# A change to a kernel

A Trainium2 kernel in raw Bass. Each change is traced through the code before it is run; then its result is given, and at the end why.

## The inputs

From the reference program:

~~~python
kernel_name = 'mk_seq_postln_d1_jaxref_r4_95c1f3'
~~~

The reference program's inputs, by name, type and shape:

~~~text
L0_attn_x: float32 [8, 1024, 256]
L0_attn_w_q: float32 [256, 256]
L0_attn_s_q: float32 []
L0_attn_b_q: float32 [256]
L0_attn_w_k: float32 [256, 256]
L0_attn_s_k: float32 []
L0_attn_b_k: float32 [256]
L0_attn_w_v: float32 [256, 256]
L0_attn_s_v: float32 []
L0_attn_b_v: float32 [256]
L0_attn_w_o: float32 [256, 256]
L0_attn_s_o: float32 []
L0_attn_b_o: float32 [256]
L0_ffn_w_gate: float32 [704, 256]
L0_ffn_w_up: float32 [704, 256]
L0_ffn_w_down: float32 [256, 704]
~~~

## The kernel

This version passes the check below. Parts that the changes do not touch are left out, as marked.

~~~python
import itertools
import math
from contextlib import ExitStack
from dataclasses import dataclass
from typing import Callable
import concourse.bass as bass
from concourse import mybir
F32 = mybir.dt.float32
F32R = mybir.dt.float32r
BF16 = mybir.dt.bfloat16
ALU = mybir.AluOpType
ACT = mybir.ActivationFunctionType
AX = mybir.AxisListType
P = 128
BANK = 512
NB, S, H = 8, 1024, 256
T = NB * S
NH, D = 16, 16
I = 704
BLK = 16
HC = H // P
GH = 4
NG = NH // GH
AV = 32
GP = GH // 2
HALF = P // 2
PARTS_Q = (0, 0, 1)
PARTS_K = (0, 1, 0)
SLOTS = len(PARTS_Q)
DV = D + 1
# ... lines 31 to 37 left out
PAIRS = 3
LOADS = 16 * 4 * SLOTS
NGR = NB * NG
READY = NGR - NG - 1
QH = S // BANK
# ... lines 43 to 55 left out
PRODUCTS = ((0, 0), (0, 1), (1, 0))
# ... lines 57 to 65 left out
class At:
    def __init__(self, r, k, unroll):
        self.r, self.k, self.u = r, k, unroll
    def plus(self, d):
        return At(self.r, self.k + d, self.u)
# ... lines 71 to 78 left out
    def ok(self, n):
        return self.r is not None or 0 <= self.k < n
# ... lines 81 to 89 left out
def wait(eng, sem, n):
    if isinstance(n, int):
        if n > 0:
            eng.wait_ge(sem, n)
    else:
        assert n.min_val > 0
        eng.wait_ge(sem, n)
class Chain:
    def __init__(self, eng, sem, per_step, i):
        self.eng, self.sem, self.n, self.per, self.i = eng, sem, 0, per_step, i
# ... lines 100 to 107 left out
def max_column(u):
    half, pair, t = max_tile_at(u)
    return (half * GP + pair) * (S // P) + t
class MaximaOut:
    def __init__(self, turned_rows, mrow, turned, parted, arrived):
        self.turned_rows, self.mrow, self.turned, self.parted, self.arrived = turned_rows, mrow, turned, parted, arrived
    def turn(self, nc, dve, negmax, i):
        wait(dve, self.parted, i.lin(2))
        nc.vector.transpose(self.turned_rows[:, :], negmax[:, i.slot(RING)]).then_inc(self.turned, 1)
    def part(self, nc, pool, i):
        pool.wait_ge(self.turned, i.lin(1, 1))
        wait(pool, self.arrived, i.lin(ARRIVED))
        nc.gpsimd.tensor_copy(self.mrow[:, 0], self.turned_rows[:, :]).then_inc(self.parted, 1)
        pool.wait_ge(self.parted, i.lin(2, 1))
        nc.gpsimd.tensor_tensor(self.mrow[:, 1], self.turned_rows[:, :], self.mrow[:, 0].bitcast(F32),
                                ALU.subtract).then_inc(self.parted, 1)
    def into_stack(self, sp, qs, i):
        sp.wait_ge(self.parted, i.lin(2, 2))
        for part in range(2):
            rows = qs[KR + part:P:HALF, i.slot(RING)].bitcast(F32).rearrange("a j (t b q) -> a (j t) b q", b=P // BQ,
                                                                             q=BQ)
            for b in range(P // BQ):
                sp.dma_start(rows[:, :, b, :], self.mrow[b * BQ:(b + 1) * BQ, part].bitcast(F32)
                             ).then_inc(self.arrived, 16)
def build(nc, x, w_q, s_q, b_q, w_k, s_k, b_k, w_v, s_v, b_v, w_o, s_o, b_o, w_gate, w_up, w_down, out):
    x_tok = x.rearrange("b s h -> (b s) h")
    out_tok = out.rearrange("b s h -> (b s) h")
    qk_dram = nc.dram_tensor("qk_parts", [2, 2, NB, H, S], F32, kind="Internal").ap()
# ... lines 136 to 148 stand in the diff
        amax_w = sb("amax_w", [P, 3, 8 * H // BLK])
        rcp_w = sb("rcp_w", [P, 3, 8 * H // BLK])
        numbers = sb("numbers", [P, 5])
        qs = sb("qs", [P, RING, GP, S], F32R)
        ks = sb("ks", [P, RING, GP, S], F32R)
        stack_in = [sem(f"stack_in{j}") for j in range(RING)]
        negmax = sb("negmax", [P, RING, MU])
        halfmax = sb("halfmax", [P, 2, QH, MU])
        turned_rows = sb("turned_rows", [P, MU])
        mrow = sb("mrow", [P, 2, MU], F32R)
        craw = sb("craw", [P, QH, BANK])
        sums = sb("sums", [GH * SB, QH, BANK // SB])
        maxima_out = MaximaOut(turned_rows, mrow, sem("mrow_turned"), sem("mrow_parted"), sem("mrow_in"))
        qk_stored = [sem(f"qk_stored{j}") for j in range(2)]
        craw_ready = sem("craw_ready")
        craw_stored = [sem(f"craw_stored{j}") for j in range(QH)]
        rden_ready = sem("rden_ready")
        rden_stored = sem("rden_stored")
        pair_in = [sem(f"pair_in{j}") for j in range(PAIRS)]
        passing_stored = sem("passing_stored")
        weights_in = [sem(f"weights_in{j}") for j in range(4)]
        qk_consts_in = [sem(f"qk_consts_in{j}") for j in range(2)]
# ... lines 171 to 174 left out
        wt_psum = sem("wt_psum")
        wt_ready = sem("wt_ready")
        wt_split = sem("wt_split")
        scales_done = sem("scales_done")
        with ExitStack() as inner:
# ... lines 180 to 190 stand in the diff
        room = sb("room", [P, PR * GH * BANK])
# ... lines 192 to 205 stand in the diff
            def _(sp):
                first.sync(sp)
                second.sync(sp)
                third.sync(sp, range(TILES_RUN))
            @block.gpsimd
# ... lines 211 to 222 left out
                second.scalar(act)
                third.scalar(act, range(FILL, TILES_RUN))
            @block.vector
            def _(dve):
# ... lines 227 to 233 stand in the diff
    TJ = C // P
    MAX_FROM = S // C + 3
    MAX_PER = 4
    TURN = MAX_FROM + MU // MAX_PER
# ... lines 238 to 241 left out
    MX, QK, VV = 2, 4, 6
    w_nat = (vals[:, LAST:].rearrange("p t h d -> p (t h d)")[:, 0:4 * HC * H]
             .rearrange("p (m c h) -> p m c h", m=4, c=HC))
    xh = qs[:, 2].rearrange("p j n -> p (j n)").rearrange("p (s c n) -> p s c n", s=2, c=HC)
    wqk = sb("wqk", [P, 2, 2, HC, H], F32R)
    xin = sb("xin", [P, 2, TJ, H])
    wv = sb("wv", [P, 2, HC, H], F32R)
# ... lines 249 to 271 left out
    def w_bank(m):
        return (MX, MX + 1, VV, MX)[m]
# ... lines 274 to 297 left out
    def sync(sp):
        def load_weights(m):
            sp.dma_start(w_nat[:, m], ws[m].rearrange("(c p) i -> p c i", p=P)).then_inc(weights_in[m], 16)
# ... lines 301 to 315 left out
        def stage_weights(job):
# ... lines 317 to 322 left out
            dst = staged(job).rearrange("p (c i) -> p c i", c=src.shape[1])
            sp.dma_start(dst, src).then_inc(stage_in, 16)
        for i in chunks():
# ... lines 326 to 329 left out
            for m in range(4):
                sp.wait_ge(qk_split, i.lin(4, m + 1))
                half = qk_dram[m // 2].rearrange("t b (c p) n -> b c p t n", p=P)
                half = half[bass.ds(i.turn(2, 1), 1), m % 2, :, :, i.slot(2) * C:(i.slot(2) + 1) * C]
# ... lines 334 to 353 left out
        for half in range(2):
# ... lines 355 to 360 left out
    def tensor(pe):
        def weights_by_input(m):
# ... lines 363 to 365 left out
            for c in range(HC):
                for o in range(HC):
                    last = nc.tensor.transpose(ps[:, w_bank(m), c * H + o * P:c * H + (o + 1) * P],
                                               w_nat[:, m, o, c * P:(c + 1) * P], ident[:, :])
            last.then_inc(wT_psum, 1)
        def transpose_x(i):
            pe.wait_ge(x_in[i.slot(2)], i.turn(2, 16, 16))
            wait(pe, x_split, i.lin(1))
            for c in range(HC):
                for j in range(TJ):
                    last = nc.tensor.transpose(ps[:, c, j * P:(j + 1) * P],
                                               xin[:, i.slot(2), j, c * P:(c + 1) * P], ident[:, :])
            last.then_inc(xT_psum, 1)
        def max_unit(i, k):
# ... lines 380 to 382 left out
            group, t, pair, bank = unit_at(u)
            if u % MU == 0:
                pe.wait_ge(stack_in[group], LOADS)
            wait(pe, max_read, u)
            for half in range(2):
                rows = slice(half * HALF, half * HALF + KR)
                last = nc.tensor.matmul(ps[:, MX + half, :], qs[rows, group, pair, t * P:(t + 1) * P],
                                        ks[rows, group, pair, bank * BANK:(bank + 1) * BANK],
                                        start=True, stop=True)
            last.then_inc(max_psum, 1)
        def queries_and_keys(i, m):
            wait(pe, qk_float, i.lin(4, m - 1))
            for n, (a, b) in enumerate(PROJECTED):
# ... lines 396 to 398 left out
                for c in range(HC):
                    last = nc.tensor.matmul(ps[:, QK + m % 2, :], wqk[:, a, m // 2, c, (m % 2) * P:(m % 2 + 1) * P],
                                            x_half[:, i.slot(2), c, :], start=n == 0 and c == 0,
                                            stop=n == len(PROJECTED) - 1 and c == HC - 1)
            last.then_inc(qk_psum, 1)
        def values(i, j):
            if j % 2 == 0:
                wait(pe, v_ready, i.lin(2, j // 2 - 1))
            for n, (a, b) in enumerate(PRODUCTS):
                x_half = xl if a else xh
                for c in range(HC):
                    last = nc.tensor.matmul(ps[:, VV + j // 2, (j % 2) * H:(j % 2 + 1) * H],
                                            x_half[:, i.slot(2), c, j * P:(j + 1) * P], wv[:, b, c, :],
                                            start=n == 0 and c == 0, stop=n == len(PRODUCTS) - 1 and c == HC - 1)
            if j % 2 == 1:
                last.then_inc(v_psum, 1)
# ... lines 415 to 450 left out
    def scalar(act):
        def copy_x(i):
            act.wait_ge(xT_psum, i.lin(1, 1))
            if i.plus(2).ok(NCH):
                load_chunk(act, i.plus(2))
            wait(act, v_psum, i.lin(2, -2))
# ... lines 457 to 463 stand in the diff
            act.wait_ge(qk_psum, i.lin(4, m + 1))
            wait(act, qk_split, i.lin(4, m - 1))
            nc.scalar.activation(qf[:, m % 2], ps[:, QK + m % 2, :], ACT.Identity,
                                 bias=b_col[:, m // 2, m % 2:m % 2 + 1],
                                 scale=s_all[:, m // 2:m // 2 + 1])
            nc.scalar.activation(parts[:, i.slot(2), m, 0], ps[:, QK + m % 2, :], ACT.Identity,
                                 bias=b_col[:, m // 2, m % 2:m % 2 + 1],
                                 scale=s_all[:, m // 2:m // 2 + 1]).then_inc(qk_float, 1)
# ... lines 472 to 475 left out
        for i in chunks():
# ... lines 477 to 480 left out
            wait(act, qk_stored[i.slot(2)], i.turn(2, 64))
            if i.k == 0:
                act.wait_ge(qk_consts_in[0], 32)
            copy_qk(i, 0)
            copy_qk(i, 1)
            if i.k == 0:
                copy_x(i.plus(1))
                act.wait_ge(qk_consts_in[1], 32)
            copy_qk(i, 2)
            copy_qk(i, 3)
    def vector(dve):
        def take_max(i, k):
            u = units(i)[k]
            if u is not None:
                group, t, pair, bank = unit_at(u)
                dve.wait_ge(max_psum, u + 1)
                both = halfmax[:, group, bank].rearrange("p (a n) -> p a n", a=2)
                nc.vector.tensor_reduce(both[:, :, pair * (S // P) + t:pair * (S // P) + t + 1], ps[:, MX:MX + 2, :],
# ... lines 499 to 503 left out
            nc.vector.tensor_tensor(whole, first, second, ALU.min).then_inc(max_whole, 1)
        def split_x(i):
            dve.wait_ge(xh_ready, i.lin(1, 1))
            nc.vector.tensor_tensor(xl[:, i.slot(2)], ps[:, 0:2, :], xh[:, i.slot(2)].bitcast(F32),
# ... lines 508 to 514 stand in the diff
            p = parts[:, i.slot(2), m]
            dve.wait_ge(qk_float, i.lin(4, m + 1))
            nc.vector.tensor_tensor(p[:, 1], qf[:, m % 2], p[:, 0].bitcast(F32),
                                    ALU.subtract).then_inc(qk_split, 1)
        def weight_scales(which):
# ... lines 520 to 524 left out
            if piece < 2:
                if piece == 0:
                    dve.wait_ge(stage_in, 16 * (job + 1))
                blocks = slice(piece * nb // 2, (piece + 1) * nb // 2)
                nc.vector.tensor_reduce(amax_w[0:np_, job, blocks], w[:, blocks], AX.X, ALU.max,
                                        apply_absolute_value=True).then_inc(scales_done, 1)
                return
            dve.wait_ge(scales_done, 4 * job + 2)
            nc.vector.tensor_scalar(amax_w[0:np_, job, 0:nb], amax_w[0:np_, job, 0:nb], 1.0 / 6.0, 1e-12,
                                    ALU.mult, ALU.max).then_inc(scales_done, 1)
            dve.wait_ge(scales_done, 4 * job + 3)
            nc.vector.reciprocal(rcp_w[0:np_, job, 0:nb], amax_w[0:np_, job, 0:nb]).then_inc(scales_done, 1)
        def values(i, n):
            dve.wait_ge(v_psum, i.lin(2, n + 1))
            for j in (2 * n, 2 * n + 1):
                last = nc.vector.scalar_tensor_tensor(
                    out=vals[:, i.k * TJ + j, :, 0:D],
                    in0=ps[:, VV + n, (j % 2) * H:(j % 2 + 1) * H].rearrange("p (h d) -> p h d", d=D),
                    scalar=s_all[:, 2:3], in1=b_row[:, 0].rearrange("p (h d) -> p h d", d=D),
                    op0=ALU.mult, op1=ALU.add)
            last.then_inc(v_ready, 1)
        split_weights(0)
        split_x(At(None, 0, 2))
        split_weights(1)
        split_weights(2)
        for i in chunks():
            if i.k == TURN:
# ... lines 552 to 557 stand in the diff
            take_max(i, 1)
            split_qk(i, 1)
            if i.k == 0:
                split_x(i.plus(1))
                dve.wait_ge(vo_consts_in, 64)
# ... lines 563 to 577 left out
def ffn_weight_jobs(wgu, wd):
    np_ = wgu.shape[0]
    return [(wgu[:, 0].rearrange("p j (n e) -> p (j n) e", e=BLK), np_, 8 * H // BLK),
            (wgu[:, 1].rearrange("p j (n e) -> p (j n) e", e=BLK), np_, 8 * H // BLK),
            (wd[:, :, :].rearrange("p c (n e) -> p (c n) e", e=BLK), P, HC * I // BLK)]
def invert_sums(nc, dve, i, sums, craw_stored, rden_ready):
    for qh in range(QH):
        dve.wait_ge(craw_stored[qh], i.lin(32, 32))
    nc.vector.reciprocal(sums[:, :, :], sums[:, :, :]).then_inc(rden_ready, 1)
def store_rden(sp, i, rden_dram, sums, rden_ready, rden_stored):
    sp.wait_ge(rden_ready, i.lin(1, 1))
    n = i.lin(1)
# ... lines 590 to 609 stand in the diff
    part = (PARTS_Q, PARTS_K)[side][j]
    for half in range(2):
        src = groups[part, bass.ds(i.lin(1), 1), half].rearrange("x d j n -> (x d) j n")
        at = half * HALF + j * D
        eng.dma_start(stack[at:at + D, n].bitcast(F32), src).then_inc(stack_in[n], 16)
def load_stacks(eng, i, qk_dram, qs, ks, stack_in):
    for side, stack in enumerate((qs, ks)):
        for j in range(len(PARTS_Q)):
# ... lines 618 to 624 stand in the diff
    SRING = 3
    MX, SC, PV = 0, 4, 7
    WB = I // 8
    FQ_PER_GROUP = 6
    FQ_STEPS = 6 * (2 * len(MIDS) + 5)
# ... lines 630 to 638 left out
    passing_in = sem("passing_in")
    passing_ready = sem("passing_ready")
# ... lines 641 to 644 left out
    BARE = (NGR - 1) * ST - AHEAD
    BARE_BANKS = (0, 2, 3, 4)
    WT = 5
# ... lines 648 to 668 left out
    def blocks():
        tile, quarter, last = 0, 0, GH * (BARE + 1)
# ... lines 671 to 718 left out
    def sync(sp):
        projections_done(sp)
        def store(i, qh):
            sp.wait_ge(craw_ready, i.lin(QH, qh + 1))
            n = i.lin(1)
            sp.dma_start(ctx_dram[bass.ds(n % NG, 1), :, bass.ds((n // NG) * S + qh * BANK, BANK)]
                         .rearrange("a p n -> (a p) n"), craw[:, qh]).then_inc(craw_stored[qh], 16)
            if qh == 0:
                wait(sp, rden_stored, i.lin(16 * QH))
            sp.dma_start(sums[:, qh], craw[D:P:AV, qh, :].rearrange("h (s n) -> h s n", s=SB)
                         ).then_inc(craw_stored[qh], 16)
        def load_passing(p):
            done = (p // (NG) + 1) * NG
# ... lines 732 to 743 stand in the diff
                load_stacks(sp, i.plus(2), qk_dram, qs, ks, stack_in)
            if i.k == 0:
                for j in range(2):
                    sp.dma_start(wgu[:, j], ffn_ws[j].rearrange("(j p) h -> p j h", p=WB)).then_inc(ffn_w_in[j], 16)
                sp.dma_start(wd[:, :, :], ffn_ws[2].rearrange("(c p) i -> p c i", p=P)).then_inc(ffn_w_in[2], 16)
            if i.plus(-1).ok(NGR):
                store_rden(sp, i.plus(-1), rden_dram, sums, rden_ready, rden_stored)
            if i.plus(-NG - 1).ok(READY):
                store_passing(i.k - NG - 1)
            if i.ok(NGR):
                store(i, 0)
            if i.plus(-NG).ok(READY):
                load_passing(i.k - NG)
# ... lines 757 to 765 stand in the diff
        def max_bank(i, u, bank):
            if u == 0 and bank == 0:
                pe.wait_ge(stack_in[i.slot(RING)], i.turn(RING, LOADS, LOADS))
            if max_number(i, u, bank) >= 4:
                pe.wait_ge(max_read, reads_done[max_number(i, u, bank) - 4])
            half, pair, t = max_tile_at(u)
            rows = slice(half * HALF, half * HALF + KR)
            nc.tensor.matmul(ps[:, MX + max_number(i, u, bank) % 4, :],
                             qs[rows, i.slot(RING), pair, t * P:(t + 1) * P],
                             ks[rows, i.slot(RING), pair, bank * BANK:(bank + 1) * BANK],
                             start=True, stop=True).then_inc(max_psum, 1)
        def score_tile(i, s, n):
# ... lines 778 to 780 left out
            wait(pe, prob_ready, i.lin(ST * GH, scores_due(i, s, n)))
            ended = number(i, s) // KT - 1
            if 0 <= ended < TURNS and number(i, s) * GH + n == turn_tile(ended):
                pe.wait_ge(craw_ready, ended + 1)
# ... lines 785 to 789 left out
            qh, kt = divmod(s, KT)
            pair, half = divmod(score_order(i, s)[n], 2)
# ... lines 792 to 803 left out
        def values(step, quarters):
            i, s = step_at(step)
            qh, kt = divmod(s, KT)
            cols = slice(quarters.start * QUARTER, quarters.stop * QUARTER)
            if quarters.start == 0:
                pe.wait_ge(prob_ready, i.lin(ST * GH, (s + 1) * GH))
                if kt == 0 and row(i, s) > 0:
                    if row(i, s) <= TURNS:
                        pe.wait_ge(prob_ready, turn_tile(row(i, s) - 1) - SRING + 1)
                    else:
                        wait(pe, craw_ready, i.lin(QH, qh))
                if i.k == 0 and s == 0:
                    pe.wait_ge(v_ready, 2 * (T // BANK))
            for h in range(GH):
                last = nc.tensor.matmul(ps[h * AV:h * AV + DV, value_banks[row(i, s)], cols],
# ... lines 819 to 821 left out
            if quarters.stop == GH:
                last.then_inc(pv_done, 1)
        def weights_across(n):
# ... lines 825 to 830 left out
            if piece == 0:
                wait(pe, wt_split, u)
            for j in range(4 * piece, 4 * piece + 4):
                last = nc.tensor.transpose(ps[:, WT + j // 4, (j % 4) * WB:(j % 4 + 1) * WB],
                                           wgu[:, m, j, c * P:(c + 1) * P], ident[0:WB, 0:WB])
            if piece == PIECES - 1:
                last.then_inc(wt_psum, 1)
# ... lines 838 to 855 left out
        for half in range(2):
            values(NGR * ST - 1, range(2 * half, 2 * half + 2))
    def scalar(act):
# ... lines 859 to 869 left out
        for i in groups():
            for s in range(ST):
                j, t = (i.plus(1), 0) if s == ST - 1 else (i, s + 1)
                before, qh = (i, s // KT - 1) if s else (i.plus(-1), QH - 1)
# ... lines 874 to 886 left out
    def vector(dve):
        def take_max(i, u, halves):
            column, at = max_column(u), MX + max_number(i, u, 0) % 4
            if len(halves) > 1:
                dve.wait_ge(max_psum, max_number(i, u, QH - 1) + 1)
# ... lines 892 to 898 left out
        def whole_max(i):
# ... lines 900 to 902 left out
            dve.wait_ge(max_read, reads_done[max_number(i, MU - 1, QH - 1)])
            nc.vector.tensor_tensor(whole, first, second, ALU.min).then_inc(max_whole, 1)
        def weights_across(u):
# ... lines 906 to 908 left out
            high, low = (wguT[:, part, c, m * I:(m + 1) * I].rearrange("p (b n) -> p b n", b=2)
                         for part in range(2))
            nc.vector.tensor_copy(high, across).then_inc(wt_ready, 1)
            dve.wait_ge(wt_ready, u + 1)
            nc.vector.tensor_tensor(low, across, high.bitcast(F32), ALU.subtract).then_inc(wt_split, 1)
# ... lines 914 to 935 left out
    def gpsimd(pool):
# ... lines 937 to 944 left out
        def pass_pair(p):
            pool.wait_ge(passing_in, 80 * (p + 1))
            nc.gpsimd.tensor_tensor(passing[:, 0], passing[:, 0], passing[:, 2],
                                    ALU.mult).then_inc(passing_ready, 1)
# ... lines 949 to 954 stand in the diff
            nc.gpsimd.tensor_tensor(sums[:, :, :], sums[:, :, :],
                                    numbers[:, 4:5].unsqueeze(2).to_broadcast([P, QH, BANK // SB]),
                                    ALU.pow).then_inc(rden_ready, 1)
        def next_maxima():
            if group[0] >= 2:
                invert(At(None, group[0] - 2, RING))
            maxima_out.part(nc, pool, At(None, group[0], RING))
            group[0] += 1
            if 0 <= group[0] - 2 - NG < READY:
# ... lines 964 to 966 left out
        pool.wait_ge(scales_done, 12)
        for job in range(3):
            pool.wait_ge(ffn_w_in[job], 16)
        for job, half in itertools.product(range(3), range(2)):
# ... lines 971 to 975 left out
            rcp = rcp_w[0:np_, job, blocks].unsqueeze(2).to_broadcast([np_, nb, BLK])
# ... lines 977 to 980 left out
            for m, (mid, gain) in enumerate(MIDS):
                dst = mag if m == 0 else tmp
# ... lines 983 to 993 left out
def feed_buffers(sb):
    IC = (I + P - 1) // P
# ... lines 996 to 1006 left out
    hg = sb("hg", [P, I])
    hq = sb("hq", [P, I])
    hT = sb("hT", [P, IC, P])
    fin = sb("fin", [P, 2, H])
# ... lines 1011 to 1017 stand in the diff
    U = 7
    NBX, NBH = H // BLK, I // BLK
    RDEN_IN, RDEN_OUT = 6, 8
    RAW = 2 * READY
    def takes(room):
        taken = [0]
        def take(*shape):
            at = taken[0]
            taken[0] = at + math.prod(shape)
            part = room[:, at:taken[0]]
            return part if len(shape) == 1 else part.rearrange("p (a b) -> p a b", a=shape[0])
# ... lines 1029 to 1047 left out
    sems = {name: sem(name) for name in names}
# ... lines 1049 to 1051 left out
    def due(eng, name, n):
        wait(eng, sems[name], min(n, NT) if isinstance(n, int) else n)
    def each(ks):
        return (At(None, k, U) for k in ks)
    def sync(sp, ks):
        def load(t):
            p = t.k // 2
# ... lines 1059 to 1080 stand in the diff
                    due(sp, "fin_ready", t.lin(1, 1))
                else:
                    sp.wait_ge(sems["last_ready"], 1)
                sp.dma_start(out_tok[bass.ds(t.lin(P), P), :], fin[:, t.slot(2)]
                             ).then_inc(stored[t.slot(2)], 16)
        for j in range(2):
            sp.wait_ge(stored[j], 16 * (NT // 2))
    def part_of(t, c):
        return slice(0, P) if c < IC - 1 else slice(t.slot(2) * HALF, (t.slot(2) + 1) * HALF)
    def across(t, c):
        if c < IC - 1:
            return slice(0, P), slice(c * P, (c + 1) * P)
        return slice(0, part_of(t, c).stop), slice(I - part_of(t, c).stop, I)
    def tensor(pe, ks, cs=range(HC)):
        def output_projection(t):
            pair, half = t.k // 2, t.k % 2
            if 0 in cs:
                if t.k < RAW:
                    pe.wait_ge(pair_in[pair % PAIRS], pair_loads(pair))
# ... lines 1100 to 1108 stand in the diff
            due(pe, "xqT_ready", t.lin(1, 1))
            due(pe, "h_made", t.lin(1))
            for n0 in range(0, 2 * I, BANK):
                n1 = min(n0 + BANK, 2 * I)
                for n, (a, b) in enumerate(PRODUCTS):
                    for c in range(HC):
                        last = nc.tensor.matmul(ps[:, GU + n0 // BANK, 0:n1 - n0], xqT[:, a, c, :],
                                                wguT[:, b, c, n0:n1], start=n == 0 and c == 0,
                                                stop=n == len(PRODUCTS) - 1 and c == HC - 1)
                if n0 < I <= n1:
                    last.then_inc(sems["gate_psum"], 1)
            last.then_inc(sems["up_psum"], 1)
        def h_by_width(t):
            due(pe, "hq_ready", t.lin(1, 1))
            for c in (4, 5, 0, 1, 2, 3):
                rows, columns = across(t, c)
                last = nc.tensor.transpose(ps[rows, HT + c // 4, (c % 4) * P:(c % 4 + 1) * P],
                                           hq[:, columns], ident[:, :])
                if c in (3, IC - 1):
                    last.then_inc(sems["hT_psum"], 1)
        def wd_across(n):
            pe.wait_ge(wt_ready, 2 * HC + n)
            for c in (2 * n, 2 * n + 1):
                for tile in range(1 if c < IC - 1 else 2):
                    rows, columns = across(At(None, tile, U), c)
                    if tile == 1:
                        pe.wait_ge(craw_ready, QH * NGR)
                    for o in range(HC):
                        last = nc.tensor.transpose(
                            ps[rows, DN[tile], (c % 2) * H + o * P:(c % 2) * H + (o + 1) * P],
                            wd[:, o, columns], ident[:, :])
            last.then_inc(wt_psum, 1)
        def down(t):
# ... lines 1142 to 1144 left out
            for c in (4, 0, 1, 2, 3):
                if c in (4, 0):
                    pe.wait_ge(sems["hT_ready"], t.lin(2, 1 if c == 4 else 2))
                last = nc.tensor.matmul(ps[:, DN[t.slot(2)], 0:H], hT[:, c, :], wdT[:, c, :],
                                        start=c == 4, stop=False)
            last.then_inc(sems["dn_read"], 1)
# ... lines 1151 to 1156 left out
        def x1_by_width(t):
            due(pe, "xq_ready", t.lin(1, 1))
            due(pe, "xqT_ready", t.lin(1))
            wait(pe, sems["hT_ready"], min(t.lin(2, 1 - 2 * 3), 2 * NT))
            for c in range(HC):
                last = nc.tensor.transpose(x_across[:, c * P:(c + 1) * P], xq[:, c * P:(c + 1) * P],
                                           ident[:, :])
            last.then_inc(sems["xt_psum"], 1)
# ... lines 1165 to 1172 left out
    def scalar(act, ks, lags=range(10)):
# ... lines 1174 to 1178 left out
        def output(t):
# ... lines 1180 to 1183 left out
            wait(act, stored[t.slot(2)], t.turn(2, 16))
# ... lines 1185 to 1217 left out
        def bend_h(t):
# ... lines 1219 to 1224 left out
            nc.scalar.activation(hm[:, n], bend_of_h[:, :], ACT.Identity,
                                 bias=numbers[:, 3:4]).then_inc(sems["hm_ready"], 1)
        def copy_wd(n):
            act.wait_ge(wt_psum, 2 * HC + n + 1)
            whole = min(2, IC - 1 - 2 * n)
            last = nc.scalar.activation(wdT[:, 2 * n:2 * n + whole, :],
                                        ps[:, DN[0], 0:whole * H].rearrange("p (c o) -> p c o", o=H), ACT.Copy)
            for tile in range(0 if whole == 2 else 2):
                rows = part_of(At(None, tile, U), IC - 1)
                last = nc.scalar.activation(wdT[rows, IC - 1, :], ps[rows, DN[tile], H:2 * H], ACT.Copy)
            last.then_inc(wt_ready, 1)
        def copy_xqT(t):
            due(act, "xt_psum", t.lin(1, 1))
            due(act, "up_psum", t.lin(1))
            nc.scalar.activation(xqT[:, 0].rearrange("p c n -> p (c n)"), x_across,
                                 ACT.Copy).then_inc(sems["xqT_high"], 1)
# ... lines 1241 to 1247 left out
    def vector(dve, ks):
        by = lambda a: a.rearrange("p (n e) -> p n e", e=BLK)
# ... lines 1250 to 1276 left out
        for i in each(ks):
# ... lines 1278 to 1292 left out
            if on1:
                due(dve, "wo_psum", t1.lin(1, 1))
                pair, half = t1.k // 2, t1.k % 2
                if t1.k < RAW:
                    dve.wait_ge(pair_in[pair % PAIRS], pair_loads(pair))
                else:
# ... lines 1299 to 1305 stand in the diff
                nc.vector.tensor_tensor(xqT[:, 1].rearrange("p c n -> p (c n)"), x_across,
                                        xqT[:, 0].rearrange("p c n -> p (c n)").bitcast(F32),
                                        ALU.subtract).then_inc(sems["xqT_ready"], 1)
            if on2 or on4:
                which = slice(0 if on4 else NBH, NBH + NBX if on2 else NBH)
# ... lines 1311 to 1323 left out
            if on2:
# ... lines 1325 to 1327 left out
                nc.vector.tensor_tensor(xg[:, :], xn[:, :], xm[:, :],
                                        ALU.subtract).then_inc(sems["xgrid_ready"], 1)
# ... lines 1330 to 1338 left out
            if t4.k == NT - 1:
                due(dve, "hsum_ready", t4.lin(1, 1))
                due(dve, "hq_ready", t4.lin(1))
                nc.vector.tensor_tensor(hg[:, :], hn[:, n4], hm[:, n4], ALU.subtract).then_inc(sems["hgrid_ready"], 1)
                due(dve, "hgrid_ready", t4.lin(1, 1))
                wait(dve, sems["hT_psum"], t4.lin(2))
                nc.vector.tensor_tensor(by(hq[:, :]), by(hg[:, :]), hs[:, n4, 1].unsqueeze(2).to_broadcast([P, NBH, BLK]),
                                        ALU.mult).then_inc(sems["hq_ready"], 1)
            if on3:
# ... lines 1348 to 1350 left out
                nc.vector.tensor_tensor(h[:, :], sg[:, :], up, ALU.mult).then_inc(sems["h_made"], 1)
# ... lines 1352 to 1355 left out
            if t7.k == NT - 1:
                due(dve, "rstd2_ready", t7.lin(1, 1))
                wait(dve, stored[t7.slot(2)], t7.turn(2, 16))
                nc.vector.tensor_scalar(fin[:, t7.slot(2)], z[:, t7.slot(2)], mv[:, second(t7), 0:1],
                                        rstd[:, second(t7), 1:2], ALU.subtract, ALU.mult).then_inc(sems["last_ready"], 1)
    def gpsimd(pool, ks):
        def power(t, n, chain, name):
            link = Chain(pool, sems[chain], 1, t)
            link(nc.gpsimd.tensor_tensor(rstd[:, n, 0:1], mv[:, n, 1:2], numbers[:, 0:1], ALU.add))
            nc.gpsimd.tensor_tensor(rstd[:, n, 1:2], rstd[:, n, 0:1], numbers[:, 1:2],
                                    ALU.pow).then_inc(sems[name], 1)
            link.close()
        for i in each(ks):
# ... lines 1369 to 1377 stand in the diff
                due(pool, "mv1_ready", t.lin(1, 1))
                due(pool, "x1_ready", t.lin(1))
                power(t, 0, "pow1_chain", "rstd1_ready")
            t = i.plus(-2)
            if t.ok(NT):
                due(pool, "xgrid_ready", t.lin(1, 1))
                due(pool, "xt_psum", t.lin(1))
                nc.gpsimd.tensor_tensor(xq[:, :].rearrange("p (n e) -> p n e", e=BLK),
                                        xg[:, :].rearrange("p (n e) -> p n e", e=BLK),
                                        xs[:, t.slot(2), 1].unsqueeze(2).to_broadcast([P, NBX, BLK]),
                                        ALU.mult).then_inc(sems["xq_ready"], 1)
            t = i.plus(-4)
            if t.ok(NT - 1):
                due(pool, "hsum_ready", t.lin(1, 1))
                nc.gpsimd.tensor_tensor(hg[:, :], hn[:, t.slot(2)], hm[:, t.slot(2)],
                                        ALU.subtract).then_inc(sems["hgrid_ready"], 1)
                due(pool, "hgrid_ready", t.lin(1, 1))
                wait(pool, sems["hT_psum"], t.lin(2))
                nc.gpsimd.tensor_tensor(hq[:, :].rearrange("p (n e) -> p n e", e=BLK),
                                        hg[:, :].rearrange("p (n e) -> p n e", e=BLK),
                                        hs[:, t.slot(2), 1].unsqueeze(2).to_broadcast([P, NBH, BLK]),
                                        ALU.mult).then_inc(sems["hq_ready"], 1)
# ... lines 1400 to 1424 left out
~~~

## The check

Each version is built for the chip and then run in the instruction-level simulator with its race detector on. The run must end, and the outputs must be finite and agree with the reference within bounds. A version can fail by a data race, a semaphore race, a deadlock, NaN or inf, wrong values, a read of memory that it has not written, or a refusal by the build. The simulator fills memory that was never written with NaN and refuses most reads of bytes that still belong to an earlier tile.

## Change 1, to the kernel above

~~~diff
--- before.py
+++ after.py
@@ -136,13 +136,15 @@
     ctx_dram = nc.dram_tensor("ctx_raw", [NG, P, T], F32, kind="Internal").ap()
     rden_dram = nc.dram_tensor("rden", [NH, T], F32, kind="Internal").ap()
     ready_dram = nc.dram_tensor("ready", [READY, P, 2 * HC * 2 * P], F32, kind="Internal").ap()
+    plus_dram = nc.dram_tensor("plus_ready", [READY, P, HC * 2 * P], F32, kind="Internal").ap()
     with ExitStack() as ctx:
         sb = lambda name, shape, dt=F32: ctx.enter_context(nc.sbuf_tensor(name, shape, dt))
         sem = lambda name: ctx.enter_context(nc.semaphore(name))
         local = lambda inner: lambda name, shape, dt=F32: inner.enter_context(nc.sbuf_tensor(name, shape, dt))
         ps = ctx.enter_context(nc.psum_tensor("ps", [P, 8, BANK], F32))
         ident = sb("ident", [P, P])
-        wT = sb("wT", [P, 2, HC, H])
+        wT = sb("wT", [P, HC, H])
+        wo_half = sb("wo_half", [P, 2, HC, H], F32R)
         s_all = sb("s_all", [P, 4])
         b_col = sb("b_col", [P, 2, HC])
         b_row = sb("b_row", [P, 2, H])
@@ -180,11 +182,12 @@
             sbi = local(inner)
             vals = sbi("vals", [P, NTILES, NH, DV])
             first = project(nc, sbi, sem, x_tok, (w_q, w_k, w_v, w_o), (s_q, s_k, s_v, s_o), (b_q, b_k, b_v, b_o),
-                            (w_gate, w_up, w_down), amax_w, rcp_w, scales_done, qk_dram, vals, ps, ident, wT, s_all, b_col, b_row, numbers, weights_in, qk_consts_in,
+                            (w_gate, w_up, w_down), amax_w, rcp_w, scales_done, qk_dram, vals, ps, ident, wT, wo_half, s_all, b_col, b_row, numbers, weights_in, qk_consts_in,
                             vo_consts_in, qs, ks, stack_in, negmax, halfmax, maxima_out, qk_stored, qk_float,
                             v_ready)
         passing = sb("passing", [P, 3, HC, 2 * P])
-        pairs = sb("pairs", [P, PAIRS, 3, HC, 2 * P])
+        pairs = sb("pairs", [P, PAIRS, 2, HC, 2 * P], F32R)
+        plus = sb("plus", [P, PAIRS, 2, H])
         wguT = sb("wguT", [P, 2, HC, 2 * I], F32R)
         wdT = sb("wdT", [P, (I + P - 1) // P, H])
         buffers = feed_buffers(sb)
@@ -192,14 +195,18 @@
         fq = sb("fq", [P, 3 * 4 * H])
         wd = sb("wd", [P, HC, I])
         spare = sb("spare", [P, 1])
+        passing_half = sb("passing_half", [P, 2, HC, 2 * P], F32R)
+        late = sb("late", [P, 2, HC, 2 * P])
+        raws = ((passing[:, 0], passing[:, 2]), (late[:, 0], late[:, 1]))
+        raw_in = sem("raw_in")
         third = feed(nc, sem, room, fq, buffers, x_tok, ctx_dram, rden_dram, out_tok, ps, ident, wT, s_all, b_row,
                      wguT, wd, wdT, wt_psum, wt_ready, wt_split, numbers, sums, craw_ready, craw_stored, rden_ready, rden_stored,
-                     ready_dram, pairs, pair_in, passing_stored)
+                     ready_dram, plus_dram, pairs, plus, raws, raw_in, pair_in, passing_stored, wo_half)
         with ExitStack() as inner:
             second = attend(nc, local(inner), sem, room, qk_dram, vals, ctx_dram, rden_dram, ps, ident,
                             (w_gate, w_up, w_down), amax_w, rcp_w, scales_done, ffn_w_in, wguT, wdT, qs, ks, stack_in,
                             negmax, halfmax, maxima_out, qk_stored, qk_float, v_ready, wt_ready, wt_split, craw, sums,
-                            craw_ready, craw_stored, rden_ready, rden_stored, x_tok, ready_dram, passing, pairs, pair_in, passing_stored, b_row,
+                            craw_ready, craw_stored, rden_ready, rden_stored, x_tok, ready_dram, plus_dram, passing, passing_half, pairs, plus, pair_in, passing_stored, b_row,
                             [fq[:, j * 4 * H:(j + 1) * 4 * H] for j in range(3)], wd, wt_psum, numbers, spare, third)
         with nc.Block() as block:
             @block.sync
@@ -227,7 +234,7 @@
                 first.vector(dve)
                 second.vector(dve)
                 third.vector(dve, range(FILL, TILES_RUN))
-def project(nc, sb, sem, x_tok, ws, ss, bs, ffn_ws, amax_w, rcp_w, scales_done, qk_dram, vals, ps, ident, wT, s_all, b_col, b_row, numbers, weights_in,
+def project(nc, sb, sem, x_tok, ws, ss, bs, ffn_ws, amax_w, rcp_w, scales_done, qk_dram, vals, ps, ident, wT, wo_half, s_all, b_col, b_row, numbers, weights_in,
             qk_consts_in, vo_consts_in, qs, ks, stack_in, negmax, halfmax, maxima_out, qk_stored, qk_float, v_ready):
     C = BANK
     NCH = T // C
@@ -457,7 +464,9 @@
             nc.scalar.activation(xh[:, i.slot(2)], ps[:, 0:2, :], ACT.Copy).then_inc(xh_ready, 1)
         def copy_weights(m):
             act.wait_ge(wT_psum, m + 1)
-            dst = (wqk[:, 0, 0], wqk[:, 0, 1], wv[:, 0], wT[:, 1])[m]
+            if m == 3:
+                nc.scalar.activation(wT[:, :, :], ps[:, w_bank(m), :].rearrange("p (c o) -> p c o", c=HC), ACT.Copy)
+            dst = (wqk[:, 0, 0], wqk[:, 0, 1], wv[:, 0], wo_half[:, 0])[m]
             nc.scalar.activation(dst, ps[:, w_bank(m), :].rearrange("p (c o) -> p c o", c=HC),
                                  ACT.Copy).then_inc(wT_ready, 1)
         def copy_qk(i, m):
@@ -508,7 +517,7 @@
                                     ALU.subtract).then_inc(x_split, 1)
         def split_weights(m):
             dve.wait_ge(wT_ready, m + 1)
-            high, low = (wqk[:, part, m] if m < 2 else wv[:, part] for part in range(2))
+            high, low = (wqk[:, part, m] if m < 2 else (wv, wo_half)[m - 2][:, part] for part in range(2))
             nc.vector.tensor_tensor(low, ps[:, w_bank(m), :].rearrange("p (c o) -> p c o", c=HC),
                                     high.bitcast(F32), ALU.subtract).then_inc(w_split, 1)
         def split_qk(i, m):
@@ -552,6 +561,8 @@
                 dve.wait_ge(max_whole, 1)
                 maxima_out.turn(nc, dve, negmax, At(None, 0, RING))
             take_max(i, 0)
+            if i.k == 1:
+                split_weights(3)
             if 0 < i.k < NCH - 1:
                 split_x(i.plus(1))
             split_qk(i, 0)
@@ -590,20 +601,22 @@
     for qh in range(QH):
         dst = rden_dram[bass.ds((n % NG) * GH, GH), bass.ds((n // NG) * S + qh * BANK, BANK)]
         sp.dma_start(dst.rearrange("h (s n) -> h s n", s=SB), sums[:, qh]).then_inc(rden_stored, 16)
-def load_raw(sp, p, x_tok, ctx_dram, rden_dram, dst, loaded):
+def load_raw(sp, p, ctx_dram, rden_dram, raw_to, rden_to, loaded):
     raw = ctx_dram.rearrange("(c g) (h a) t -> c (g h) a t", c=HC, a=AV)[:, :, 0:D, :]
     rden = rden_dram.rearrange("(c h) t -> c h t", c=HC)
     tokens = bass.ds(p * 2 * P, 2 * P)
     for c in range(HC):
-        sp.dma_start(dst[:, 0, c], raw[c, :, :, tokens]).then_inc(loaded, 16)
-        sp.dma_start(dst[:, 2, c], rden[c, :, tokens].unsqueeze(1).to_broadcast([NH // HC, D, 2 * P])
+        sp.dma_start(raw_to[:, c], raw[c, :, :, tokens]).then_inc(loaded, 16)
+        sp.dma_start(rden_to[:, c], rden[c, :, tokens].unsqueeze(1).to_broadcast([NH // HC, D, 2 * P])
                      ).then_inc(loaded, 16)
-    sp.dma_start(dst[:, 1], x_tok[tokens, :].rearrange("(j p) h -> p j h", p=P)).then_inc(loaded, 16)
-def load_ready(sp, p, ready_dram, pairs, pair_in):
-    sp.dma_start(pairs[:, p % PAIRS, 0:2], ready_dram[p].rearrange("p (a c n) -> p a c n", a=2, c=HC)
+def load_x(sp, p, x_tok, dst, loaded):
+    sp.dma_start(dst, x_tok[bass.ds(p * 2 * P, 2 * P), :].rearrange("(j p) h -> p j h", p=P)).then_inc(loaded, 16)
+def load_ready(sp, p, ready_dram, plus_dram, pairs, plus, pair_in):
+    sp.dma_start(pairs[:, p % PAIRS].bitcast(F32), ready_dram[p].rearrange("p (a c n) -> p a c n", a=2, c=HC)
                  ).then_inc(pair_in[p % PAIRS], 16)
+    sp.dma_start(plus[:, p % PAIRS], plus_dram[p].rearrange("p (j h) -> p j h", j=2)).then_inc(pair_in[p % PAIRS], 16)
 def pair_loads(p):
-    return sum(16 if q < READY else 80 for q in range(p % PAIRS, p + 1, PAIRS))
+    return sum(32 if q < READY else 16 for q in range(p % PAIRS, p + 1, PAIRS))
 def load_stack(eng, i, side, j, qk_dram, stack, stack_in):
     n = i.slot(RING)
     groups = qk_dram[side].rearrange("t b (g j a d) n -> t (b g) a d j n", d=D, a=2, j=GP)
@@ -618,7 +631,7 @@
             load_stack(eng, i, side, j, qk_dram, stack, stack_in)
 def attend(nc, sb, sem, room, qk_dram, vals, ctx_dram, rden_dram, ps, ident, ffn_ws, amax_w, rcp_w,
            scales_done, ffn_w_in, wguT, wdT, qs, ks, stack_in, negmax, halfmax, maxima_out, qk_stored, qk_float, v_ready, wt_ready, wt_split, craw, sums,
-           craw_ready, craw_stored, rden_ready, rden_stored, x_tok, ready_dram, passing, pairs, pair_in, passing_stored, b_row, fq, wd,
+           craw_ready, craw_stored, rden_ready, rden_stored, x_tok, ready_dram, plus_dram, passing, passing_half, pairs, plus, pair_in, passing_stored, b_row, fq, wd,
            wt_psum, numbers, spare, fill):
     KT = S // P
     ST = QH * KT
@@ -732,12 +745,14 @@
             for qh in range(QH):
                 sp.wait_ge(craw_stored[qh], 32 * done)
             sp.wait_ge(rden_stored, 16 * QH * done)
-            wait(sp, passing_stored, 16 * p)
-            load_raw(sp, p, x_tok, ctx_dram, rden_dram, passing, passing_in)
+            wait(sp, passing_stored, 32 * p)
+            load_raw(sp, p, ctx_dram, rden_dram, passing[:, 0], passing[:, 2], passing_in)
+            load_x(sp, p, x_tok, passing[:, 1], passing_in)
         def store_passing(p):
-            sp.wait_ge(passing_ready, 2 * (p + 1))
-            sp.dma_start(ready_dram[p].rearrange("p (a c n) -> p a c n", a=2, c=HC), passing[:, 0:2]
+            sp.wait_ge(passing_ready, 4 * (p + 1))
+            sp.dma_start(ready_dram[p].rearrange("p (a c n) -> p a c n", a=2, c=HC), passing_half[:, :].bitcast(F32)
                          ).then_inc(passing_stored, 16)
+            sp.dma_start(plus_dram[p].rearrange("p (j h) -> p j h", j=2), passing[:, 1]).then_inc(passing_stored, 16)
         for i in groups():
             if i.ok(NGR - 2):
                 wait(sp, pv_done, i.lin(ST))
@@ -757,9 +772,9 @@
             if i.ok(NGR - 1):
                 maxima_out.into_stack(sp, qs, i.plus(1))
             if i.k == NGR - 3:
-                sp.wait_ge(passing_stored, 16 * PAIRS)
+                sp.wait_ge(passing_stored, 32 * PAIRS)
                 for p in range(PAIRS):
-                    load_ready(sp, p, ready_dram, pairs, pair_in)
+                    load_ready(sp, p, ready_dram, plus_dram, pairs, plus, pair_in)
             if i.ok(NGR):
                 store(i, 1)
     def tensor(pe):
@@ -949,6 +964,12 @@
             for j in range(2):
                 last = nc.gpsimd.tensor_tensor(passing[:, 1, j], passing[:, 1, j], b_row[:, 1], ALU.add)
             last.then_inc(passing_ready, 1)
+            pool.wait_ge(passing_ready, 4 * p + 1)
+            wait(pool, passing_stored, 32 * p)
+            nc.gpsimd.tensor_copy(passing_half[:, 0], passing[:, 0]).then_inc(passing_ready, 1)
+            pool.wait_ge(passing_ready, 4 * p + 3)
+            nc.gpsimd.tensor_tensor(passing_half[:, 1], passing[:, 0], passing_half[:, 0].bitcast(F32),
+                                    ALU.subtract).then_inc(passing_ready, 1)
         def invert(i):
             for qh in range(QH):
                 pool.wait_ge(craw_stored[qh], i.lin(32, 32))
@@ -1011,7 +1032,7 @@
     return stats, mv, rstd, centre, bend_of_x, bend_of_h, xm, xqT, blocks, hm, hg, hq, hT, fin
 def feed(nc, sem, room, first_room, buffers, x_tok, ctx_dram, rden_dram, out_tok, ps, ident, wT, s_all, b_row, wguT, wd, wdT,
          wt_psum, wt_ready, wt_split, numbers, sums, craw_ready, craw_stored, rden_ready, rden_stored,
-         ready_dram, pairs, pair_in, passing_stored):
+         ready_dram, plus_dram, pairs, plus, raws, raw_in, pair_in, passing_stored, wo_half):
     NT = T // P
     IC = (I + P - 1) // P
     DN, WO, HT, GU = (0, 7), 1, 2, 4
@@ -1059,22 +1080,29 @@
             due(sp, "wo_used", t.lin(1, 2 - 2 * PAIRS))
             if p < READY:
                 if p == PAIRS:
-                    sp.wait_ge(passing_stored, 16 * (READY - 1))
+                    sp.wait_ge(passing_stored, 32 * (READY - 1))
                 if p == READY - 1:
-                    sp.wait_ge(passing_stored, 16 * READY)
-                load_ready(sp, p, ready_dram, pairs, pair_in)
+                    sp.wait_ge(passing_stored, 32 * READY)
+                load_ready(sp, p, ready_dram, plus_dram, pairs, plus, pair_in)
             else:
-                if p == READY:
-                    for qh in range(QH):
-                        sp.wait_ge(craw_stored[qh], 32 * NGR)
-                    sp.wait_ge(rden_stored, 16 * QH * NGR)
-                load_raw(sp, p, x_tok, ctx_dram, rden_dram, pairs[:, p % PAIRS], pair_in[p % PAIRS])
+                load_x(sp, p, x_tok, plus[:, p % PAIRS], pair_in[p % PAIRS])
+        def load_late(p):
+            if p == READY:
+                sp.wait_ge(passing_stored, 32 * READY)
+                for qh in range(QH):
+                    sp.wait_ge(craw_stored[qh], 32 * NGR)
+                sp.wait_ge(rden_stored, 16 * QH * NGR)
+            if p >= READY + 2:
+                sp.wait_ge(sems["wo_psum"], 2 * p - 2)
+            load_raw(sp, p, ctx_dram, rden_dram, *raws[p % 2], raw_in)
         for i in each(ks):
             if i.k == RDEN_OUT:
                 store_rden(sp, At(None, NGR - 1, U), rden_dram, sums, rden_ready, rden_stored)
             t = i.plus(2 * (PAIRS - 1))
             if i.k % 2 == 0 and i.k > 0 and t.ok(NT):
                 load(t)
+            if i.k % 2 == 0 and READY <= i.k // 2 + 1 and i.plus(2).ok(NT):
+                load_late(i.k // 2 + 1)
             t = i.plus(-9)
             if t.ok(NT):
                 if t.k < NT - 1:
@@ -1100,9 +1128,15 @@
                 else:
                     pe.wait_ge(sems["ctx_ready"], t.k - RAW + 1)
                 due(pe, "wo_used", t.lin(1))
+            tokens = slice(half * P, (half + 1) * P)
             for c in cs:
-                last = nc.tensor.matmul(ps[:, WO, 0:H], pairs[:, pair % PAIRS, 0, c, half * P:(half + 1) * P], wT[:, 1, c, :],
-                                        start=c == 0, stop=c == HC - 1)
+                if t.k >= RAW:
+                    last = nc.tensor.matmul(ps[:, WO, 0:H], raws[pair % 2][0][:, c, tokens], wT[:, c, :],
+                                            start=c == 0, stop=c == HC - 1)
+                    continue
+                for n, (a, b) in enumerate(PRODUCTS):
+                    last = nc.tensor.matmul(ps[:, WO, 0:H], pairs[:, pair % PAIRS, a, c, tokens], wo_half[:, b, c, :],
+                                            start=n == 0 and c == 0, stop=n == len(PRODUCTS) - 1 and c == HC - 1)
             if HC - 1 in cs:
                 last.then_inc(sems["wo_psum"], 1)
         def gate_and_up(t):
@@ -1299,7 +1333,7 @@
                     dve.wait_ge(sems["xb_ready"], t1.k - RAW + 1)
                 due(dve, "x1_ready", t1.lin(1))
                 nc.vector.scalar_tensor_tensor(out=y[:, :], in0=ps[:, WO, 0:H], scalar=s_all[:, 3:4],
-                                               in1=pairs[:, pair % PAIRS, 1, half], op0=ALU.mult,
+                                               in1=plus[:, pair % PAIRS, half], op0=ALU.mult,
                                                op1=ALU.add).then_inc(sems["wo_used"], 1)
             if on3:
                 due(dve, "xqT_high", t3.lin(1, 1))
@@ -1369,9 +1403,10 @@
             if RAW <= i.k < NT:
                 pair, half = i.k // 2, i.k % 2
                 pool.wait_ge(pair_in[pair % PAIRS], pair_loads(pair))
-                raw, rcp = (pairs[:, pair % PAIRS, part, :, half * P:(half + 1) * P] for part in (0, 2))
+                pool.wait_ge(raw_in, 64 * (pair - READY + 1))
+                raw, rcp = (part[:, :, half * P:(half + 1) * P] for part in raws[pair % 2])
                 nc.gpsimd.tensor_tensor(raw, raw, rcp, ALU.mult).then_inc(sems["ctx_ready"], 1)
-                with_b = pairs[:, pair % PAIRS, 1, half]
+                with_b = plus[:, pair % PAIRS, half]
                 nc.gpsimd.tensor_tensor(with_b, with_b, b_row[:, 1], ALU.add).then_inc(sems["xb_ready"], 1)
             t = i.plus(-1)
             if t.ok(NT):
~~~

### Trace

1. The hunks in order.
- build: adds `plus_dram` [27,P,512]; `wT` shrinks to [P,2,256]; `wo_half` F32R [P,2,2,256] is new.
- calls: `pairs` becomes [P,3,2,2,256] F32R; `plus`, `passing_half`, `late`, `raws` and semaphore `raw_in` are new.
- project: `copy_weights(3)` writes `wT` and `wo_half[:, 0]`; `split_weights(3)` runs in chunk 1 and reads bank 2.
- loaders: `load_raw` loses x, `load_x` is added, `load_ready` has two DMAs, and `pair_loads` counts 32 or 16.
- attend: `passing_stored` steps by 32, `passing_ready` by 4; Pool gets a copy and a subtract.
- feed: `load` for p >= 27 brings only x; `load_late` brings ctx and rden; the projection is three F32R products below tile 54 and plain F32 above; DVE and Pool read `plus` and `raws`.

2. Constants. NGR = 32, READY = 27, RAW = 54, NT = 64, PAIRS = 3. Raw pairs are 27 to 31. `raws[p % 2]` gives late, passing, late, passing, late.

3. Space. `wT` -2048, `wo_half` +4096, `pairs` -6144, `plus` +6144, `passing_half` +4096, `late` +4096: a net 10240 bytes per partition. The sizes in `attend` are partly left out, so no total can be formed. `pairs` plus `plus` keep the old 18432 bytes, so what follows keeps its offset from the start of `passing`. This matters because `vals` was released before `passing` is placed: `passing` is 6144 bytes, within the 8 x 1088 bytes of batch 0, and it is first loaded after group 3 is stored. `pairs` and `plus` end at 24576, inside batches 0 to 2, and are loaded from group 29. `passing_half` and `late` come after the later buffers, past the 69632 bytes of `vals`.

4. Bank 2 and the new split. Is the bank still intact when DVE reads it in chunk 1? Max units start at chunk `MAX_FROM` = 5 and the first waits `stack_in[0]`. The batch-0 stacks need chunk 1's `qk_split`, which DVE increments after `split_weights(3)`. `dve.wait_ge(wT_ready, 4)` follows both ACT reads, since the increment sits on the second activation. ACT and DVE thus do not meet in the bank. The call of `copy_weights(3)` is left out, so its place in ACT's order is not visible.

5. Operands. `wo_half` low is a DVE subtract with one PSUM input, legal as for `wv`. Pool's copy and subtract touch SBUF only. The DMAs into F32R go through `bitcast(F32)`. In the late branch both matmul operands are F32; in the other both are F32R. Starts: `n == 0 and c == 0`, once in bank WO; the stop is at n = 2, c = 1. A fill that passes c separately keeps the same flags.

6. `pass_pair`. p = 0: `passing_in` reaches 64 + 16 = 80. Multiply gives `passing_ready` 1, adds 2; the copy waits for 1, and gives 3; the subtract waits for 3 and gives 4; SP waits for 4. p = 26: 105, 107, 108. Pool's different cores work on the same partitions here and a wait separates each producer from its reader. The overwrite of `passing_half` waits for `32 * p`, the full count of the earlier stores. SP issues store p-1 before load p, so Pool's new wait cannot block the load it depends on.

7. The feed's ready loads. At p = 3 the wait for 832 was already met by `load_passing(26)` at group 30; p = 26 waits 864. Slot reuse waits `wo_used` >= 2p - 4, which covers both tiles of pair p - 3. `pair_loads` per slot agrees: 32 up to 26, 16 afterwards. Only one load per slot is ever in flight.

8. `load_late` trips. SP i.k = 52: p = 27 into `late`, after `passing_stored` 864, `craw_stored` 1024 and `rden_stored` 1024. i.k = 54: p = 28 into `passing[:, 0]` and `[:, 2]`; the earlier readers finished, as 864 was waited for. i.k = 56: p = 29 into `late` waits `wo_psum` 56, so tiles 54 and 55 have been read. i.k = 60: p = 31 waits 60. Data reuse of both buffers is closed by `sems["wo_psum"], 2 * p - 2`.

9. Deadlock there? At i.k = 56, `load(30)` already waits `wo_used` 56, at least as strong as the new wait. At i.k = 60 tile 59's projection is needed while stores through tile 50 have been issued; the printed `stored` wait for tile t needs only tile t-2. Nothing printed makes a cycle.

10. The semaphore `raw_in`. It is one semaphore for both buffers. Each `load_late` issues four DMAs of 16. Pool at tile 54 does `pool.wait_ge(raw_in, 64 * (pair - READY + 1))`, which is 64. May pair 28's loads be in flight before that wait is met? SP between `load_late(27)` and `load_late(28)` waits for a finished tile's `fin_ready` at i.k - 9 (43, 44) and, in `load(29)`, `wo_used` >= 54, which means tiles 0 to 53. None of those tiles reads raw pair 27, and `p >= READY + 2` skips the wait for p = 28. So eight DMAs can be outstanding on `raw_in`.

11. Does an order come from elsewhere? `wo_used` 54 is DVE's use of tile 53, fed by PE's projection of tile 53 from pair 26. Pool's raw wait stands at Pool step 54, before its power for tile 53, which itself follows that DVE result. No printed wait leads from the completion of pair 27's four DMAs to SP's issue of pair 28's. The Trainium skill's DMA page says completion is not FIFO per issuing engine, and that two DMAs in flight sharing a semaphore let early completions fill the count. With three DMAs of pair 27 landed and one of pair 28, 64 is met while part of `late` is stale.

12. The same at the next pair: 29 is issued after tile 55, and Pool's wait for 128 belongs to tile 56. Increments of 28 and 29 can both be pending. Much of the rest of the design uses a semaphore per slot: `pair_in[p % PAIRS]`, `stored[t.slot(2)]`, `x_in[i.slot(2)]`; `raw_in` alone is shared by two slots with overlapping loads. `passing_in` is shared too, but its next load waits for the last pair's store.

13. Weighing. Space and the place of `copy_weights(3)` stay unseen. Values, flags and buffer reuse hold. The wait on `raw_in` for 64 can be met by increments of either pair's loads, with no edge between them; the multiply of `late` then also lacks an order with its loads, but the ambiguous wait comes first. In time the DMAs are likely far apart, so only a check of orderings sees it. The forecast is a semaphore race on `raw_in`.

Verdict before the run: it fails with a semaphore race (chance of passing: 24 in 100).

### Result

The version failed with a semaphore race.

~~~text
SemaphoreRace: Pool (I-3455) waits for semaphore $153 raw_in >= 64, which can be met by SP (I-1721) (incremented it to 16), SP (I-1722) (incremented it to 32), SP (I-1723) (incremented it to 48), SP (I-1724) (incremented it to 64) and also by SP (I-1722) (incremented it to 32), SP (I-1723) (incremented it to 48), SP (I-1724) (incremented it to 64), SP (I-1731) (incremented it to 80): on hardware the wait may pass after either.
~~~

## Trying a fix

Steps 10 to 12 found it. I-1721 to I-1724 match the four loads of pair 27, and I-1731 is, by its count of 80, likely pair 28's first. `raw_in` must become one semaphore per buffer, each counting only its own pairs; no added wait is needed.

~~~diff
--- before.py
+++ after.py
@@ -199,5 +199,5 @@
         late = sb("late", [P, 2, HC, 2 * P])
         raws = ((passing[:, 0], passing[:, 2]), (late[:, 0], late[:, 1]))
-        raw_in = sem("raw_in")
+        raw_in = [sem(f"raw_in{j}") for j in range(2)]
         third = feed(nc, sem, room, fq, buffers, x_tok, ctx_dram, rden_dram, out_tok, ps, ident, wT, s_all, b_row,
                      wguT, wd, wdT, wt_psum, wt_ready, wt_split, numbers, sums, craw_ready, craw_stored, rden_ready, rden_stored,
@@ -1095,5 +1095,5 @@
             if p >= READY + 2:
                 sp.wait_ge(sems["wo_psum"], 2 * p - 2)
-            load_raw(sp, p, ctx_dram, rden_dram, *raws[p % 2], raw_in)
+            load_raw(sp, p, ctx_dram, rden_dram, *raws[p % 2], raw_in[p % 2])
         for i in each(ks):
             if i.k == RDEN_OUT:
@@ -1404,5 +1404,5 @@
                 pair, half = i.k // 2, i.k % 2
                 pool.wait_ge(pair_in[pair % PAIRS], pair_loads(pair))
-                pool.wait_ge(raw_in, 64 * (pair - READY + 1))
+                pool.wait_ge(raw_in[pair % 2], 64 * ((pair - READY) // 2 + 1))
                 raw, rcp = (part[:, :, half * P:(half + 1) * P] for part in raws[pair % 2])
                 nc.gpsimd.tensor_tensor(raw, raw, rcp, ALU.mult).then_inc(sems["ctx_ready"], 1)
~~~

Pairs 27, 29 and 31 count 64, 128 and 192 on one semaphore, pairs 28 and 30 count 64 and 128 on the other. Pair p's loads wait `wo_psum` 2p - 2, hence for Pool's multiplies and waits of pair p - 2, so no later increment can meet an earlier wait. One more semaphore is needed. A second fault in left-out lines could still show, but the printed orders look closed, so a pass is likely. Chance of passing: 86 in 100.

The patched version passed the check.

The run confirms that the build, values and both race checks accept the split; the patched version was not run on a chip. It cures the fault and gives up no overlap: pairs 27 and 28 may still load together. The forecast's "Pair p's loads wait `wo_psum` 2p - 2" is false for those two, which `if p >= READY + 2` exempts, but each is the first on its semaphore. Its "must become one semaphore per buffer" is too strong: a wait by SP for the full count of the earlier pair before it issues the next pair's loads would also give an order, but would give up that overlap; it was not run.

## Why change 1 failed

A wait for a count tells one load from the next only if each increment that it does not count is ordered after the wait or after the increments that it does count. Pair 28's increments on `raw_in` had neither order. Before the change, raw loads counted on `pair_in[p % PAIRS]`, and a slot was loaded again only after `wo_used` covered its earlier pair.

The Trainium skill's DMA page gives the ground: two DMAs in flight on one semaphore can fill each other's count. On a chip Pool could multiply bytes of `late` that have not landed. Harm is possible, though it needs late completions; not run.

The trace in hindsight. Steps 10 and 11 decided it and hold, down to the mix of increments. One clause is false and changes nothing: step 6 says that Pool's different cores work on the same partitions. All operands there span partitions from 0, so no core reads what another core wrote; the waits that step 6 counts are as stated.

The second hazard, the multiply of `late` unordered with its loads, comes from the same wait and is gone in the patched version. Steps 3 and 4 left open the total space and the place of `copy_weights(3)`, both in left-out lines. The patched version keeps both unchanged, so they pass the check.

To carry over. When DMA loads move to two alternating buffers, check whether the increments of the next buffer's load are ordered after the consumer's wait for the previous one, or after the increments that this wait counts. If they have neither order, one cumulative semaphore is ambiguous: give each buffer its own and keep one of these orders between the loads of each buffer, or add a wait that gives one of them on the shared semaphore.
